# A change to a kernel

A Trainium2 kernel in raw Bass. Each change is traced through the code before it is run; then its result is given, and at the end why.

## The inputs

From the reference program:

~~~python
kernel_name = 'mk_xattn_ffn_d1_seqx_r4_9c85bd'
~~~

The reference program's inputs, by name, type and shape:

~~~text
x: float32 [8, 512, 256]
ctx_1024: float32 [8, 512, 256]
L0_xattn_Wq: float32 [256, 256]
L0_xattn_Wkv: float32 [256, 512]
L0_xattn_Wo: float32 [256, 256]
L0_xattn_rel_bias: float32 [32, 16]
L0_ffn_gate_weight: float32 [32, 256]
L0_ffn_e_score_correction_bias: float32 [32]
L0_ffn_experts_gate_up: float32 [32, 256, 256]
L0_ffn_experts_down: float32 [32, 256, 128]
L0_ffn_shared_gate_w: float32 [256, 256]
L0_ffn_shared_up_w: float32 [256, 256]
L0_ffn_shared_down_w: float32 [256, 256]
~~~

## The kernel

This version passes the check below. Parts that the changes do not touch are left out, as marked.

~~~python
import numpy as np
import concourse.bass as bass
import concourse.mybir as mybir
from contextlib import ExitStack
F32 = mybir.dt.float32
BF16 = mybir.dt.bfloat16
I32 = mybir.dt.int32
U32 = mybir.dt.uint32
ALU = mybir.AluOpType
ACT = mybir.ActivationFunctionType
X = mybir.AxisListType.X
P = 128
B, S, E = 8, 512, 256
H, D = 16, 16
TB = S // P
# ... lines 16 to 21 left out
def runs(pairs_):
    first = [i for i in pairs_ if i - 1 not in pairs_]
    last = [i for i in pairs_ if i + 1 not in pairs_]
    return [(2 * pairs_.index(i), 2 * i, 2 * (j - i + 1)) for i, j in zip(first, last)]
# ... lines 26 to 39 left out
CH = 2 * TB * 4
ON_POOL = [2 * (k // 8) + k % 2 in POOL_PAIRS for k in range(CH)]
NS = H * TB
NE, TOPK, NG, TOPG, SCALE = 32, 6, 8, 4, 2.5
# ... lines 44 to 49 left out
NY = TOPK * B * S
SENT = -1e30
class Count:
    def __init__(self, sem, per=1, ahead=2):
        self.sem, self.per, self.ahead = sem, per, ahead
    def value(self, n, part=None):
        return (n + self.ahead) * self.per + (self.per if part is None else part)
def stand_alone(eng, passed):
    eng.sem_inc(passed, 1)
def build(nc, a, out):
    ctx = ExitStack()
    counts = []
    def sem(name):
        return ctx.enter_context(nc.semaphore(name))
    def count(name, per=1, ahead=2):
        c = Count(sem(name), per, ahead)
        counts.append(c)
        return c
    def dram(name, shape, dt):
        return nc.dram_tensor(name, shape, dt, kind="Internal").ap()
    with ctx:
        sc = dict(
# ... lines 72 to 76 left out
            negmax=dram("negmax", [B, 3, NS, P], BF16),
# ... lines 78 to 83 left out
        c1, c2 = project_counts(count, sem), attend_counts(count, sem)
        c3, c4, c5 = route_counts(count, sem), expert_counts(count, sem), combine_counts(count, sem)
        with ExitStack() as held:
            ident = held.enter_context(nc.sbuf_tensor("ident", [P, P], F32))
            identb = held.enter_context(nc.sbuf_tensor("identb", [P, P], BF16))
# ... lines 89 to 96 left out
            project(nc, a, sc, counts, sem, c1, c2, passed, ident, identb, near, weights[:, 0:2 * TB * S], qs, ks)
            with nc.sbuf_tensor("acc", [P, B, TB, E], F32) as acc:
                attend(nc, a, sc, c2, c3, passed, ident, identb, near, nearb, qs, ks, tiles, weights, c4["weights"], spare, acc, ready)
                experts(nc, a, sc, c4, c5, passed, ident, tiles, weights, acc, ready)
                combine(nc, a, sc, c5, passed, ident, acc, weights, out)
class Tables:
    def __init__(self, es, nc, a, sc, sem, ident, identb, banks, small, diagonals, rest, parts):
        def sb(name, shape, dt=F32):
            return es.enter_context(nc.sbuf_tensor("tb_" + name, shape, dt))
        self.a, self.sc, self.ident, self.identb = a, sc, ident, identb
        self.loaded, self.dve, self.pe, self.act, self.out = (sem("tb_" + n) for n in ("loaded", "dve", "pe", "act", "out"))
        self.rel, self.relmax, self.relT = sb("rel", [H, BUCKETS]), sb("relmax", [H, 1]), sb("relT", [BUCKETS, H])
        self.oh_diag, self.oh_far = sb("oh_diag", [BUCKETS, DIAG]), sb("oh_far", [BUCKETS, TB * S])
        self.ediag, self.krows32 = sb("ediag", [H, DIAG]), sb("krows32", [KS - ROW_MAX, S])
        self.krows16 = sb("krows16", [KS - ROW_MAX, S], BF16)
# ... lines 112 to 114 left out
    def load(self, sp):
        for dst, src in ((self.ident, "eye"), (self.rel, "rel_bias"), (self.oh_diag, "onehot_diag"), (self.oh_far, "onehot_far"),
# ... lines 117 to 128 left out
    def less_max(self, v):
        dve = self.dve
        v.wait_ge(self.loaded, 80)
        v.tensor_copy(self.identb[:, :], self.ident[:, :]).then_inc(dve, 1)
# ... lines 133 to 137 left out
    def split_far(self, v):
        dve, fparts, frest = self.dve, self.fparts, self.frest
        v.wait_ge(self.pe, 3)
        for k in range(TB):
            at = slice(k * S, (k + 1) * S)
            v.tensor_copy(fparts[:, 0, at], self.pf[k]).then_inc(dve, 1)
        v.wait_ge(dve, 4 + TB)
        for k in range(TB):
            at = slice(k * S, (k + 1) * S)
# ... lines 147 to 154 left out
    def diagonals_out(self, s):
        s.wait_ge(self.pe, 2)
        s.copy(self.ediag[:, :], self.pd).then_inc(self.act, 1)
    def products(self, t):
        t.wait_ge(self.dve, 3)
        t.transpose(self.pt, self.frest[:, 0, 0:BUCKETS], self.ident[0:H, 0:H]).then_inc(self.pe, 1)
# ... lines 161 to 167 left out
def project_counts(count, sem):
    return dict(
        weights=sem("pr_weights"), near_in=sem("pr_near_in"), half=sem("pr_half"),
        x_in=[count(f"pr_x_in{u}", 16) for u in range(2)], c_in=[count(f"pr_c_in{u}", 16) for u in range(2)],
        parts_out=[count(f"pr_parts_out{u}", 16) for u in range(2)], v_out=[count(f"pr_v_out{u}", 16) for u in range(2)],
        stats=count("pr_stats", 8), rstd=count("pr_rstd", 2), xn=count("pr_xn", TB),
        tp=count("pr_tp", 2), xnT=count("pr_xnT", 2), mm=count("pr_mm", 4), part1=count("pr_part1", 4),
        rest=count("pr_rest", 4), part2=count("pr_part2", 4), part3=count("pr_part3", 4),
        vmm=count("pr_vmm", 2), v=count("pr_v", 2),
    )
def project(nc, a, sc, counts, sem, c, c2, passed, ident, identb, near, scratch, qs, ks):
    def pair(name, shape, dt=F32):
        return [es.enter_context(nc.sbuf_tensor(f"pr_{name}{u}", shape, dt)) for u in range(2)]
    with ExitStack() as es:
# ... lines 182 to 190 left out
        tables = Tables(es, nc, a, sc, sem, ident, identb, qk, tp[1], tp[0], scratch, ks[:, 1, :, :])
# ... lines 192 to 297 left out
        def _(s):
            def xnT_out(n, u):
                for i in range(EC):
                    s.wait_ge(c["tp"].sem, c["tp"].value(n, i + 1))
                    s.wait_ge(c["mm"].sem, c["mm"].value(n - 2, 2))
                    s.copy(xnT[u][:, i, :], tp[i][:, :]).then_inc(c["xnT"].sem, 1)
            def body(n, u, it, last):
                s.wait_ge(c["parts_out"][u].sem, c["parts_out"][u].value(it - 1))
                for w in range(4 + 1):
                    if w < 4:
                        s.wait_ge(c["mm"].sem, c["mm"].value(n, w + 1))
                        s.copy(parts[u][:, w, 0, :], qk[w][:, :]).then_inc(c["part1"].sem, 1)
                    if w >= 1:
                        s.wait_ge(c["rest"].sem, c["rest"].value(n, w))
                        s.copy(parts[u][:, w - 1, 1, :], rest[(w - 1) % 2][:, :]).then_inc(c["part2"].sem, 1)
                s.wait_ge(c["v_out"][u].sem, c["v_out"][u].value(it - 1))
                for i in range(2):
                    s.wait_ge(c["vmm"].sem, c["vmm"].value(n, i + 1))
                    s.copy(vt[u][:, :, 2 * i:2 * i + 2, :],
# ... lines 317 to 327 left out
        def _(t_):
            def transposes(n, u):
                for i in range(EC):
                    t_.wait_ge(c["xn"].sem, c["xn"].value(n))
                    t_.wait_ge(c["xnT"].sem, c["xnT"].value(n - 1, i + 1))
                    for t in range(TB):
                        last = t_.transpose(tp[i][:, t * P:(t + 1) * P], xn[u][:, t, i * P:(i + 1) * P], ident[:, :])
# ... lines 335 to 361 left out
            t_.wait_ge(tables.dve, FAR_READ)
            t_.wait_ge(c["weights"], 32)
            with t_.Fori(0, B // 2 - 1) as it:
                for u in range(2):
                    body(it * 2 + u, u, it, False)
            body(B - 2, 0, B // 2 - 1, False)
            body(B - 1, 1, B // 2 - 1, True)
def attend_counts(count, sem):
    return dict(
        once=sem("at_once"), rows=sem("at_rows"), raw_in=sem("at_raw_in"), near=sem("at_near"), near_rest=sem("at_near_rest"),
# ... lines 372 to 378 stand in the diff
    )
NH2 = NS // 2
CATCH_UP = 4
def score_tiles(k, first):
    if not first:
        return [(1, 2 * k), (1, 2 * k + 1)]
    if k < CATCH_UP:
        return [(0, NS - 4 * (CATCH_UP - k) + i) for i in range(4)]
# ... lines 387 to 393 stand in the diff
AT_O = [14, 20, 28]
RT_ADD, RT_STATS, RT_AGGR, RT_RSTD, RT_XN, RT_XT, RT_LG = (11, 13), (12, 14), 16, 16, 18, (22, 24), 26
# ... lines 396 to 405 stand in the diff
    heads = slice(H // 2 * half, H // 2 * (half + 1))
    for i, (qi, ki) in enumerate(TERMS):
        for k, dst, part in ((0, qs, qi), (1, ks, ki)):
            src = sc["parts"][bass.ds(n, 1), k, heads.start * D:heads.stop * D, part, :].rearrange("o (h d) s -> (o d) h s", d=D)
            sp.dma_start(dst[i * D:(i + 1) * D, odd, heads, :], src).then_inc(loaded[half].sem, 16)
def near_range(kb):
    lo, hi = kb * P + NEAR_LO, kb * P + NEAR_LO + NEAR_W
    return max(lo, 0), min(hi, S), max(lo, 0) - lo
def route_counts(count, sem):
    return dict(
        once=sem("rt_once"), init=sem("rt_init"), end=sem("rt_end"), pads=sem("rt_pads"), padrow=sem("rt_padrow"),
        tab=sem("rt_tab"), tiles=sem("rt_tiles"), dummy=sem("rt_dummy"), base_out=count("rt_base_out", 16),
        scat=[count(f"rt_scat{u}", 16 * TB * TOPK, 0) for u in range(2)],
        shift=count("rt_shift", 2), stats=count("rt_stats", 8), rstd=count("rt_rstd", 2), xn=count("rt_xn", TB), tp=count("rt_tp", 2),
        xT=count("rt_xT", 2), lg=count("rt_lg"), ex=count("rt_ex", 2), r=count("rt_r", R_STEPS),
        cnt=count("rt_cnt"), up=count("rt_up", 2), silu=count("rt_silu", 2), h=count("rt_h", 4),
        dn=count("rt_dn", 2), base=count("rt_base", 2),
# ... lines 423 to 428 left out
def attend(nc, a, sc, c, r, passed, ident, identb, near, nearb, qs, ks, tiles, weights, weights_in, spare, acc, ready):
    with ExitStack() as es:
        def sb(name, shape, dt=F32):
            return es.enter_context(nc.sbuf_tensor("at_" + name, shape, dt))
        def rt(name, shape, dt=F32):
            return es.enter_context(nc.sbuf_tensor("rt_" + name, shape, dt))
        def pair(name, shape, dt=F32):
            return [rt(f"{name}{u}", shape, dt) for u in range(2)]
        def ps(name, shape, dt=F32):
            return es.enter_context(nc.psum_tensor("at_" + name, shape, dt))
        wo = sb("wo", [P, EC, E])
        vt = sb("vt", [P, TB, H, VW])
        vc = spare[:, 0:TB * E].rearrange("p (g k w) -> p g k w", g=H // 4, k=TB)
        pr = [sb(f"pr{i}", [P, 2, S]) for i in range(4)]
        o_sb = [sb(f"o_sb{i}", [P, S]) for i in range(2)]
        raw = [b[:, :, :].rearrange("p j s -> p (j s)")[:, 0:2 * NEAR_W].rearrange("p (h w) -> p h w", h=2) for b in pr[0:len(PE_PAIRS)]]
        rc = sb("rc", [P, TB, 4])
# ... lines 446 to 452 stand in the diff
        before32, half = rt("before32", [P, P]), rt("half", [P, TB])
        rows, slots = pair("rows", [P, TB, ROWW]), pair("slots", [P, TB, TOPK], U32)
        pairs = [b[:, :, E:ROWW].rearrange("p t (e c) -> p t e c", c=2) for b in rows]
        rows_i = [b[:, :, :, 1].bitcast(I32) for b in pairs]
        xT = [acc[:, n, :, :].rearrange("p t (c q) -> p c t q", c=EC) for n in range(B)]
        nmean = rt("nmean", [P, TB])
        st, mv, var, rstd = rt("st", [P, TB, 6]), rt("mv", [P, TB, 2]), rt("var", [P, TB]), rt("rstd", [P, TB])
        ex, sig, sfc = rt("ex", [P, TB, NE]), rt("sig", [P, TB, NE]), rt("sfc", [P, TB, NE])
        gmax, gtop, gleft = rt("gmax", [P, TB, NG]), rt("gtop", [P, TB, 8]), rt("gleft", [P, TB, NG])
        cand, left, top = rt("cand", [P, TB, NE + 8]), rt("left", [P, TB, NE + 8]), rt("top", [P, TB, 8])
        selb, wgt = rt("selb", [P, TB + 1, NE], BF16), rt("wgt", [P, TB, NE + 1])
        wsum, winv = rt("wsum", [P, TB]), rt("winv", [P, TB])
        carry, key, ktop = rt("carry", [P, NE]), rt("key", [P, TB, NE]), rt("ktop", [P, TB, 8])
        first_row, nil = rt("first_row", [P, NE]), rt("nil", [P, NE])
        h = [pr[u] for u in range(2)]
        sg = [pr[2 + u][:, 0, :] for u in range(2)]
        padrow, padidx = rt("padrow", [P, ROWW]), rt("padidx", [P, NE], I32)
        held, ends, ntile, nti = rt("held", [P, NE]), rt("ends", [P, NE]), rt("ntile", [P, NE]), rt("nti", [P, NE], I32)
        index, ind, ind2 = rt("index", [P, 2]), rt("ind", [P, 2, NE]), rt("ind2", [P, 2, NE])
        ring = rt("ring", [P, YR])
        num, start, tab_i = rt("num", [P, 2]), rt("start", [P, 2]), rt("tab_i", [P, 3, 2], I32)
        sp_ = [ps(f"s{i}", [P, S]) for i in range(3)]
# ... lines 475 to 481 stand in the diff
        up, down = [(st_[0], st_[1]), (st_[2], sp_[0])], [b[:, :].rearrange("p (t e) -> p t e", e=E) for b in sp_[1:3]]
        block = es.enter_context(nc.Block())
        x_rows = a["x"].rearrange("(b t p) e -> b p t e", b=B, t=TB)
        pieces = [("up", 0, 0), ("up", 0, 1)]
        for n in range(1, B):
            pieces += [("up", n, 0), ("down", n - 1, 0), ("up", n, 1), ("down", n - 1, 1)]
        pieces += [("down", B - 1, 0), ("down", B - 1, 1)]
        def pad(eng, experts):
            with eng.Fori(experts.start // 4, experts.stop // 4) as e4:
                for e in range(4):
                    at = eng.value_load(padidx[0:1, bass.ds(e4 * 4 + e, 1)], min_val=0, max_val=PADS - P)
                    eng.dma_start(sc["slots"][bass.ds(at, P), :], padrow[:, :]).then_inc(r["pads"], 16)
# ... lines 494 to 500 stand in the diff
                sp.dma_start(qs[ROW_MAX:ROW_FAR, n % 2, H // 2 * i:H // 2 * (i + 1), :].rearrange("t h s -> t (h s)"),
                             sc["negmax"][n:n + 1, :, NH2 * i:NH2 * (i + 1)].rearrange("o t c q -> (o t) (c q)")).then_inc(c["nm_in"][i].sem, 16)
            def values_in(n):
                sp.dma_start(vc[:, :, :, :], sc["v"][n]).then_inc(c["v_in"].sem, 16)
            def residual(n):
                sp.wait_ge(c["x1_out"].sem, c["x1_out"].value(n - 2))
                sp.wait_ge(r["xn"].sem, r["xn"].value(n - 2))
                sp.dma_start(x1[n % 2][:, :, :], x_rows[n]).then_inc(c["res"].sem, 16)
            def store(n):
                sp.wait_ge(c["x1"].sem, c["x1"].value(n))
# ... lines 511 to 518 left out
            for dst_, src in ((gate, a["gateT"].rearrange("(c p) e -> p c e", p=P)), (wsh, a["shared"]), (wsd, a["shared_dn"]),
                              (ebias, a["ebias"].to_broadcast([P, NE])),
                              (regions, a["regions"]), (before32, a["before"])):
                sp.dma_start(dst_[tuple(slice(None) for _ in dst_.shape)], src).then_inc(r["once"], 16)
            for n in range(B):
# ... lines 524 to 533 left out
                if n + 2 < B:
                    sp.wait_ge(c["st"].sem, c["st"].value(n, CH))
# ... lines 536 to 540 left out
            for i in range(B):
                part = slice(i * (NE // B * WE), (i + 1) * (NE // B * WE))
# ... lines 543 to 548 left out
            sp.wait_ge(r["end"], T_LAST)
            sp.dma_start(sc["tiletab"].rearrange("w p c -> p w c"), tab_i[:, :, :]).then_inc(r["tab"], 16)
            pad(sp, range(NE // 2))
            sp.wait_ge(r["tab"], 16)
            sp.dma_start(tiles[:, :, :], sc["tiletab"].rearrange("w p c -> (w p c)").rearrange("(o w i) -> o w i", o=1, w=3)).then_inc(r["tiles"], 16)
            pad(sp, range(NE // 2, NE))
            sp.wait_ge(c["x1_out"].sem, c["x1_out"].value(B - 1))
            sp.wait_ge(r["tiles"], 16)
            sp.wait_ge(r["dummy"], 16)
            sp.wait_ge(r["pads"], 16 * NE)
        @block.vector
# ... lines 560 to 581 stand in the diff
                v.wait_ge(c["on"].sem, c["on"].value(n, g))
                v.reciprocal(rc[:, :, :], heads[:, :, :, D]).then_inc(c["rc"].sem, 1)
                v.wait_ge(c["rc"].sem, c["rc"].value(n, g + 1))
                v.wait_ge(c["onp"].sem, c["onp"].value(n - 1))
                v.tensor_tensor(on[:, :, 4 * g * D:4 * (g + 1) * D].rearrange("p t (h d) -> p t h d", d=D), heads[:, :, :, 0:D],
                                rc[:, :, :].rearrange("p t (h o) -> p t h o", o=1).to_broadcast([P, TB, 4, D]), ALU.mult).then_inc(c["on"].sem, 1)
            def add_residual(n, i):
                v.wait_ge(c["wo"].sem, c["wo"].value(n, i + 1))
                if i == 0:
                    v.wait_ge(c["res"].sem, c["res"].value(n))
                half_ = x1[n % 2][:, 2 * i:2 * i + 2, :]
                v.tensor_add(half_, mp[:, :, :].rearrange("p a b -> p (a b)").rearrange("p (t e) -> p t e", e=E), half_).then_inc(c["x1"].sem, 1)
# ... lines 594 to 611 left out
            def choose(b):
# ... lines 613 to 645 left out
                step(lambda: v.memset(top[:, :, TOPK:8], SENT))
# ... lines 647 to 658 left out
                assert done[0] == R_CHOSEN, done
# ... lines 660 to 662 left out
                step(*[lambda t=t: v.tensor_tensor_scan(rows_i[u][:, t, :], m_sel[:, t * NE:(t + 1) * NE], first_row[:, :],
                                                        float(b * S * TOPK + t * TOPK), ALU.add, ALU.add) for t in range(TB)])
# ... lines 665 to 667 left out
                assert done[0] == R_COUNTED, done
# ... lines 669 to 671 left out
                step(lambda: v.tensor_scalar(slots[u][:, :, :], ktop[:, :, 0:TOPK], -1.0, None, ALU.add))
                assert done[0] == R_STEPS, done
            def tables():
# ... lines 675 to 690 left out
                step(lambda: v.tensor_tensor(ind[:, :, :], i3(index[:, :]), e3(ends[:, :]), ALU.is_ge))
# ... lines 692 to 696 left out
                step(lambda: v.tensor_sub(start[:, :], index[:, :], start[:, :]))
                step(lambda: v.tensor_scalar(start[:, :], start[:, :], float(P), None, ALU.mult))
                step(lambda: v.scalar_tensor_tensor(start[:, :], num[:, :], float(REG), start[:, :], ALU.mult, ALU.add))
                step(lambda: v.tensor_scalar(tab_i[:, 0, :], start[:, :], float(PADS), None, ALU.min))
                step(lambda: v.tensor_scalar(ready[:, :], ring[:, :], ends[:, NE - 1:NE], None, ALU.add))
                step(lambda: v.tensor_scalar(ready[:, :], ready[:, :], 3, None, ALU.logical_shift_right))
                step(lambda: v.tensor_scalar(ready[:, :], ready[:, :], 1.0, 16.0, ALU.max, ALU.mult))
                assert done[0] == T_LAST and YR == 8
            choices = {}
            def choosing(b, steps):
                if b not in choices:
                    choices[b] = choose(b)
                for _ in range(steps):
                    next(choices[b], None)
# ... lines 711 to 718 stand in the diff
                        for ahead, j in score_tiles(k, first):
# ... lines 720 to 727 stand in the diff
                        if k in RT_ADD:
                            add_residual(n - 1, RT_ADD.index(k))
                        if k in RT_STATS:
                            at = 2 * RT_STATS.index(k)
                            stats(n - 1, range(at, at + 2))
                        if k == RT_AGGR:
                            aggregate(n - 1)
                        if k in RT_CHOOSE:
                            choosing(n - 1, RT_CHOOSE[k])
                    if n >= 2:
                        if k in RT_CHOOSE_ON:
# ... lines 739 to 741 left out
            def tail():
                for k in range(len(pieces) + 1):
# ... lines 744 to 749 left out
                    if k in TAIL_WO:
                        add_residual(B - 1, TAIL_WO.index(k))
                    if k == TAIL_STATS:
                        stats(B - 1, range(2))
                        stats(B - 1, range(2, TB))
                        aggregate(B - 1)
                    if k in TAIL_CHOOSE:
                        choosing(B - 1, min(TAIL_CHOOSE_STEPS, 14 - TAIL_CHOOSE_STEPS * TAIL_CHOOSE.index(k)))
                    if k == TAIL_COUNT_LAST:
                        choosing(B - 1, 4)
                        tables()
                    if k >= 1:
                        what, b, i = pieces[k - 1]
                        if what == "up":
# ... lines 764 to 771 stand in the diff
            v.tensor_copy(before[:, :], before32[:, :]).then_inc(r["init"], 1)
            v.tensor_scalar(carry[:, :], regions[:, :], 1.0, None, ALU.add).then_inc(r["init"], 1)
            v.wait_ge(r["init"], 13)
            for n in range(B):
                batch(n)
            tail()
        @block.scalar
        def _(s):
            def exp(n, k):
                s.wait_ge(c["pv"].sem, c["pv"].value(n, (k - 4) // 2 + 1))
# ... lines 782 to 784 left out
                    s.activation(pr[k % 4][:, j, :], st_[m % 3][:, :], ACT.Exp).then_inc(c["ex"].sem, 1)
            def o_out(n, g):
                s.wait_ge(c["pv"].sem, c["pv"].value(n, 4 * g + 4))
                s.wait_ge(c["op"].sem, c["op"].value(n, g - 1))
                s.copy(o_sb[g % 2][:, :], op[:, :]).then_inc(c["o"].sem, 1)
            def v_out(n, g):
                if g == 0:
                    s.wait_ge(c["v_in"].sem, c["v_in"].value(n))
                s.copy(vt[:, :, 4 * g:4 * g + 4, 0:D], vc[:, g, :, :].rearrange("p k (h d) -> p k h d", d=D)).then_inc(c["v"].sem, 1)
            def onT_out(n, i):
# ... lines 795 to 804 stand in the diff
                    if b >= 2:
                        s.wait_ge(r["scat"][b % 2].sem, r["scat"][b % 2].value(b // 2 - 1))
                s.activation(rows[b % 2][:, t, 0:E], x1[b % 2][:, t, :], ACT.Identity, bias=nmean[:, t:t + 1],
                             scale=rstd[:, t:t + 1]).then_inc(r["xn"].sem, 1)
            def xT_out(b, i):
                s.wait_ge(r["tp"].sem, r["tp"].value(b, i + 1))
                s.copy(xT[b][:, i, :, :], mp[:, :, :]).then_inc(r["xT"].sem, 1)
            def logits_exp(b):
                s.wait_ge(r["lg"].sem, r["lg"].value(b))
                s.wait_ge(r["r"].sem, r["r"].value(b - 1, 1))
# ... lines 815 to 821 left out
            def shared_out(b, i):
                s.wait_ge(r["dn"].sem, r["dn"].value(b, i + 1))
                s.copy(acc[:, b, 2 * i:2 * i + 2, :], down[i]).then_inc(r["base"].sem, 1)
            def batch(n):
                first, last = n == 0, n == B - 1
                for k in range(CH):
                    if not first:
                        if k == 2:
                            o_out(n - 1, 3)
                            v_out(n, 3)
                        if k - 1 in (AT_ON0, AT_ON1):
                            onT_out(n - 1, (AT_ON0, AT_ON1).index(k - 1))
                        if RT_XN < k <= RT_XN + TB:
                            normalise(n - 1, k - 1 - RT_XN)
                        if k - 1 in RT_XT:
                            xT_out(n - 1, RT_XT.index(k - 1))
                        if k - 1 == RT_LG:
                            logits_exp(n - 1)
                    if k in (10, 18, 26):
# ... lines 841 to 850 stand in the diff
                for k in range(len(pieces)):
                    if k in TAIL_ON:
                        onT_out(B - 1, TAIL_ON.index(k))
                    if k == TAIL_XN:
                        for t in range(TB):
                            normalise(B - 1, t)
                    if k in TAIL_XT:
                        xT_out(B - 1, TAIL_XT.index(k))
                    if k == TAIL_LG:
                        logits_exp(B - 1)
# ... lines 861 to 865 left out
            def near_part(p):
                for i in range(len(PE_PAIRS)):
                    if p:
                        s.wait_ge(c["near_rest"], (p - 1) * len(PE_PAIRS) + i + 1)
                    s.copy(nearb[:, p, 2 * i:2 * i + 2, :], raw[i]).then_inc(c["near"], 1)
            s.wait_ge(c["raw_in"], 16 * len(PE_PAIRS))
            near_part(0)
            for h_ in range(0, HP, 2):
                s.activation(near[:, h_:h_ + 2, :], near[:, h_:h_ + 2, :], ACT.Exp).then_inc(c["near"], 1)
            near_part(1)
            s.wait_ge(c["v_ones"], 2)
# ... lines 877 to 883 stand in the diff
        @block.gpsimd
        def _(g_):
            def near_bias(n, k):
                g, kb, two = k // 8, k // 2 % TB, k % 2
                lo, hi, at = near_range(kb)
                h_ = 2 * POOL_PAIRS.index(2 * g + two)
                g_.wait_ge(c["ex"].sem, c["ex"].value(n, 2 * k + 2))
                g_.tensor_tensor(pr[k % 4][:, :, lo:hi], pr[k % 4][:, :, lo:hi], near[:, h_:h_ + 2, at:at + hi - lo],
                                 ALU.mult).then_inc(c["mul"].sem, 1)
            def norm(b):
# ... lines 894 to 903 left out
            def scatter(b, i):
                t, j = i // TOPK, i % TOPK
                if i == 0:
                    g_.wait_ge(r["r"].sem, r["r"].value(b))
                    stand_alone(g_, passed)
                g_.indirect_dma_start(sc["slots"], bass.IndirectOffsetOnAxis(ap=slots[b % 2][:, t, j:j + 1], axis=0),
                                      rows[b % 2][:, t, :], None).then_inc(r["scat"][b % 2].sem, 16)
# ... lines 911 to 927 left out
            g_.iota(first_row[:, 0:1], [[0, 1]], base=-1, channel_multiplier=TB * TOPK, allow_small_or_imprecise_dtypes=True).then_inc(init, 1)
            g_.iota(index[:, :], [[1, 2]], base=0, channel_multiplier=2, allow_small_or_imprecise_dtypes=True).then_inc(init, 1)
            g_.iota(ring[:, :], [[-1, YR]], base=YR - 1, channel_multiplier=0, allow_small_or_imprecise_dtypes=True).then_inc(init, 1)
            g_.wait_ge(init, 11)
            near_rest(1)
            g_.memset(padrow[:, E:ROWW].rearrange("p (e c) -> p e c", c=2)[:, :, 1].bitcast(I32), 1 << 20).then_inc(r["padrow"], 1)
            g_.wait_ge(c["near"], NEAR_DONE)
            for n in range(B):
                for k in range(CH):
                    if ON_POOL[k]:
# ... lines 938 to 947 stand in the diff
                if i == 6:
                    norm(B - 1)
                scatter(B - 2, i)
            for i in range(TB * TOPK):
                scatter(B - 1, i)
            for u in range(2):
                g_.wait_ge(r["scat"][u].sem, r["scat"][u].value(B // 2 - 1))
        @block.tensor
        def _(t):
            def scores(n, j):
                h_, qb = j // TB, j % TB
                if j == 0 or j >= 3:
                    t.wait_ge(c["mx"].sem, c["mx"].value(n, max(j - 2, 0)))
                if j in (0, NH2):
                    stack = c["stack"][j // NH2]
                    t.wait_ge(stack.sem, stack.value(n))
                t.matmul(sp_[j % 3][:, :], qs[0:KQ, n % 2, h_, qb * P:(qb + 1) * P], ks[0:KQ, n % 2, h_, :], start=True, stop=True).then_inc(c["s"].sem, 1)
            def chunk(n, k, between):
                g, kb, two = k // 8, k // 2 % TB, k % 2
                if k in (0, CH // 2):
                    nm_in = c["nm_in"][k // (CH // 2)]
                    t.wait_ge(nm_in.sem, nm_in.value(n))
                for j in range(2):
# ... lines 971 to 978 left out
                    if not ON_POOL[k]:
                        lo, hi, at = near_range(kb)
                        for p in range(3):
                            last = t.matmul(st_[m % 3][:, lo:hi], identb[:, :], nearb[:, p, 2 * PE_PAIRS.index(2 * g + two) + j, at:at + hi - lo],
# ... lines 983 to 998 left out
            def o_back(n, g, misc_free):
                t.wait_ge(c["o"].sem, c["o"].value(n, g + 1))
                misc_free()
                for q in range(TB):
                    last = t.transpose(mp[:, q, :], o_sb[g % 2][:, q * P:(q + 1) * P], ident[:, :])
                last.then_inc(c["op"].sem, 1)
            def on_back(n, i):
# ... lines 1006 to 1009 left out
                for q in range(TB):
                    last = t.transpose(mp[:, q, :], on[:, q, i * P:(i + 1) * P], ident[:, :])
                last.then_inc(c["onp"].sem, 1)
            def project_out(n, i):
                if i == 0:
                    t.wait_ge(c["onT"].sem, c["onT"].value(n))
                else:
                    t.wait_ge(c["x1"].sem, c["x1"].value(n, 1))
                out = mp[:, :, :].rearrange("p a b -> p (a b)")
                for q in range(2):
                    for i2 in range(EC):
                        last = t.matmul(out[:, q * E:(q + 1) * E], onT[:, i2, (2 * i + q) * P:(2 * i + q + 1) * P], wo[:, i2, :],
# ... lines 1022 to 1033 stand in the diff
                    misc_free()
                else:
                    t.wait_ge(r["xT"].sem, r["xT"].value(b, 1))
                for q in range(TB):
                    last = t.transpose(mp[:, q, :], rows[b % 2][:, q, i * P:(i + 1) * P], ident[:, :])
                last.then_inc(r["tp"].sem, 1)
            def logits(b):
                t.wait_ge(r["xT"].sem, r["xT"].value(b))
                for q in range(TB):
                    for i in range(EC):
                        last = t.matmul(m_lg[:, q, :], xT[b][:, i, q, :], gate[:, i, :], start=(i == 0), stop=(i == EC - 1))
                last.then_inc(r["lg"].sem, 1)
            def count(b, misc_free):
                t.wait_ge(r["r"].sem, r["r"].value(b, R_SELECTED))
                misc_free()
                t.matmul(m_sel, identb[:, :], selb[:, 0:TB, :], start=True, stop=True)
                t.matmul(m_cnt, before[:, :], selb[:, :, :], start=True, stop=False)
                for q in range(TB):
                    last = t.matmul(m_cnt[:, q + 1:TB + 1, :], ones[:, :], selb[:, q:q + 1, :].to_broadcast([P, TB - q, NE]),
                                    start=False, stop=(q == TB - 1))
                last.then_inc(r["cnt"].sem, 1)
# ... lines 1055 to 1068 left out
            def batch(n):
                first, last = n == 0, n == B - 1
                def counted():
                    t.wait_ge(r["r"].sem, r["r"].value(n - 2, R_COUNTED))
                for k in range(CH):
                    todo = [] if last else score_tiles(k, first)
                    def one():
                        if todo:
                            ahead, j = todo.pop(0)
                            scores(n + ahead, j)
                    chunk(n, k, one)
                    one()
                    if k == 1 and not first:
                        values(n - 1, CH // 2 - 1)
                    if k % 2 and k >= 3:
                        values(n, (k - 3) // 2)
# ... lines 1085 to 1091 stand in the diff
                            o_back(n - 1, 3, lambda: (t.wait_ge(c["nmT"].sem, c["nmT"].value(n)),
                                                      t.wait_ge(c["on"].sem, c["on"].value(n - 1, 3))))
                        if k in (AT_ON0, AT_ON1):
                            on_back(n - 1, (AT_ON0, AT_ON1).index(k))
                        if k in (AT_WO0, AT_WO1):
                            project_out(n - 1, (AT_WO0, AT_WO1).index(k))
                        if k in RT_XT:
                            rows_back(n - 1, RT_XT.index(k), lambda: t.wait_ge(c["on"].sem, c["on"].value(n, 2)))
                        if k == RT_LG:
                            logits(n - 1)
                    if n >= 2 and k == RT_COUNT:
                        count(n - 2, lambda: t.wait_ge(c["on"].sem, c["on"].value(n, 1)))
                    if k == AT_MAX_BACK and not last:
                        maxima_back(n + 1, 0, counted if n >= 2 else lambda: t.wait_ge(c["on"].sem, c["on"].value(n, 1)))
                    if k in AT_O:
                        g = AT_O.index(k)
                        def read():
                            if g == 0 and first:
                                t.wait_ge(c["nmT"].sem, c["nmT"].value(n))
# ... lines 1111 to 1117 stand in the diff
                                t.wait_ge(c["on"].sem, c["on"].value(n, g))
                            else:
                                t.wait_ge(r["ex"].sem, r["ex"].value(n - 1))
                        o_back(n, g, read)
            def tail():
                values(B - 1, CH // 2 - 1)
                t.wait_ge(c["ex"].sem, c["ex"].value(B - 1))
                t.wait_ge(c["mx"].sem, c["mx"].value(B - 1))
                for k in range(len(pieces)):
                    if k == TAIL_O:
                        o_back(B - 1, 3, lambda: t.wait_ge(c["on"].sem, c["on"].value(B - 1, 3)))
                    if k in TAIL_ON:
                        on_back(B - 1, TAIL_ON.index(k))
                    if k == TAIL_COUNT:
                        count(B - 2, lambda: t.wait_ge(c["onT"].sem, c["onT"].value(B - 1)))
                    if k in TAIL_WO:
                        if k == TAIL_WO[0]:
                            t.wait_ge(r["r"].sem, r["r"].value(B - 2, R_COUNTED))
                        project_out(B - 1, TAIL_WO.index(k))
                    if k in TAIL_XT:
                        rows_back(B - 1, TAIL_XT.index(k), lambda: t.wait_ge(c["x1"].sem, c["x1"].value(B - 1)))
                    if k == TAIL_LG:
                        logits(B - 1)
                    if k == TAIL_COUNT_LAST:
                        count(B - 1, lambda: t.wait_ge(r["ex"].sem, r["ex"].value(B - 1)))
# ... lines 1143 to 1147 left out
            for j in range(NH2):
# ... lines 1149 to 1152 left out
            maxima_back(0, 0, lambda: None)
            for j in range(NH2, NS - 4 * CATCH_UP):
# ... lines 1155 to 1162 left out
def expert_counts(count, sem):
    def each(name, per=1, ahead=2, ring=2):
        return [count(f"ex_{name}{u}", per, ahead) for u in range(ring)]
# ... lines 1166 to 1170 left out
def result_rows(sc):
    return sc["y"].rearrange("(n p t j) e -> n p t (j e)", t=TB, j=TOPK, p=P)
def result_buffers(weights):
    return [weights[:, u * TB * TOPK * E:(u + 1) * TB * TOPK * E].rearrange("p (t j e) -> p t j e", t=TB, j=TOPK) for u in range(CR)]
def load_results(sp, sc, c, y, n):
    for k, tiles in zip(c["y_in"][n % CR], (slice(0, TB // 2), slice(TB // 2, TB))):
        sp.dma_start(y[n % CR][:, tiles, :, :].rearrange("p t j e -> p t (j e)"), result_rows(sc)[n, :, tiles]).then_inc(k.sem, 16)
def experts(nc, a, sc, c, c5, passed, ident, tiles, weights, acc, ready):
    with ExitStack() as es:
        def ring(k, name, shape, dt=F32):
            return [es.enter_context(nc.sbuf_tensor(f"ex_{name}{u}", shape, dt)) for u in range(k)]
        def banks(name):
            return [es.enter_context(nc.psum_tensor(f"ex_{name}{u}", [P, 512], F32)) for u in range(2)]
# ... lines 1184 to 1213 left out
        def _(sp):
# ... lines 1215 to 1218 left out
            def body(u, it, at, first, last):
                if first and u < B:
# ... lines 1221 to 1232 left out
        def _(g):
            def body(u, it, at, first, last):
# ... lines 1235 to 1242 left out
        def _(s):
            def hT_out(v, at, first):
                s.wait_ge(step("ht", v).sem, at("ht", v))
                if not (first and v < 2):
                    s.wait_ge(step("dn", v - 2).sem, at("dn", v - 2))
                s.copy(hT[v % 2][:, :], hp[v % 2][:, 0:P]).then_inc(step("hT", v).sem, 1)
            def xT_out(v, at):
                s.wait_ge(step("tp", v).sem, at("tp", v))
                s.copy(xT[v % 2][:, :, :], tp_[v % 2]).then_inc(step("xT", v).sem, 1)
            def body(u, it, at, first, last):
# ... lines 1253 to 1256 left out
                if u or not first:
                    hT_out(u - 1, at, first)
# ... lines 1259 to 1263 left out
        def _(v):
# ... lines 1265 to 1276 left out
            def body(u, it, at, first, last):
                w = u - 2
                choice(it * U + u, u, at, not first)
                v.wait_ge(step("silu", u).sem, at("silu", u))
                v.tensor_tensor(h[u % 2][:, :], sg[u % 2][:, :], up_[u % 2][:, 1, :], ALU.mult).then_inc(step("h", u).sem, 1)
                if w >= 0 or not first:
                    weigh(w, at, not first or w >= YR)
                if last:
                    part = slice(u % 2 * TB // 2, (u % 2 + 1) * TB // 2)
# ... lines 1286 to 1291 left out
        def _(t):
            def x_back(v, at):
                t.wait_ge(step("x_in", v).sem, at("x_in", v))
                for i in range(EC):
                    last = t.transpose(tp_[v % 2][:, i, :], x[v % U][:, i * P:(i + 1) * P], ident[:, :])
# ... lines 1297 to 1299 left out
            def down(v, at, w, first):
                t.wait_ge(step("hT", v).sem, at("hT", v))
                if not (first and v < 2):
# ... lines 1303 to 1306 left out
            def h_back(v, at):
                t.wait_ge(step("h", v).sem, at("h", v))
                t.transpose(hp[v % 2][:, 0:P], h[v % 2][:, :], ident[:, :]).then_inc(step("ht", v).sem, 1)
            def body(u, it, at, first, last):
# ... lines 1311 to 1318 left out
                if u or not first:
                    h_back(u - 1, at)
                if u >= 2 or not first:
                    if u < 2:
                        held[u - 2] = weights_of(it * U + (u - 2))
                    down(u - 2, at, held[u - 2], first)
# ... lines 1325 to 1335 left out
def combine_counts(count, sem):
    return dict(y_in=[[count(f"co_y_in{u}{i}", 16) for i in range(2)] for u in range(CR)], out=sem("co_out"),
                add=count("co_add", ADDS), rest=count("co_rest", 2))
ADDS = CV + 2
def combine(nc, a, sc, c, passed, ident, acc, weights, out):
    U = CR
    with ExitStack() as es:
# ... lines 1343 to 1359 left out
        def _(v):
            for n in range(B):
# ... lines 1362 to 1368 left out
                for half in range(2):
                    at = slice(half * TB // 2, (half + 1) * TB // 2)
# ... lines 1371 to 1373 left out
        def _(t):
            for n in range(B):
# ... lines 1376 to 1379 left out
                for half in range(2):
                    for j in range(CV, TOPK):
                        mm = t.matmul(rest[n % 2][half][:, :], ident[:, :], y[n % U][:, 2 * half:2 * half + 2, j, :], start=(j == CV), stop=(j == TOPK - 1))
                    mm.then_inc(c["rest"].sem, 1)
def shape_constants():
# ... lines 1385 to 1393 left out
    return dict(
        eye=np.eye(P, dtype=np.float32), onehot_diag=onehot_diag, onehot_far=onehot_far, krows=krows,
        before=np.triu(np.ones((P, P), np.float32), 1),
        regions=np.broadcast_to(np.arange(NE, dtype=np.float32)[None, :] * REG, (P, NE)).copy(),
# ... lines 1398 to 1424 left out
~~~

## The check

Each version is built for the chip and then run in the instruction-level simulator with its race detector on. The run must end, and the outputs must be finite and agree with the reference within bounds. A version can fail by a data race, a semaphore race, a deadlock, NaN or inf, wrong values, a read of memory that it has not written, or a refusal by the build. The simulator fills memory that was never written with NaN and refuses most reads of bytes that still belong to an earlier tile.

## Change 1, to the kernel above

~~~diff
--- before.py
+++ after.py
@@ -372,7 +372,7 @@
         stack=[count(f"at_stack{i}", 16 * 2 * len(TERMS)) for i in range(2)], res=count("at_res", 16), x1_out=count("at_x1_out", 16),
         nm_out=[count(f"at_nm_out{i}", 16) for i in range(2)], nm_in=[count(f"at_nm_in{i}", 16) for i in range(2)],
         v_in=count("at_v_in", 16), v=count("at_v", H // 4), v_ones=sem("at_v_ones"),
-        s=count("at_s", NS), mx=count("at_mx", NS, 3), nm=count("at_nm", 10), nmp=count("at_nmp", 2), nmT=count("at_nmT", 2),
+        s=count("at_s", NS), mx=count("at_mx", NS, 3), nmp=count("at_nmp", 2), nmT=count("at_nmT", 8),
         st=count("at_st", 2 * CH), ex=count("at_ex", 2 * CH), mul=count("at_mul", sum(ON_POOL)), pv=count("at_pv", CH // 2),
         o=count("at_o", 4), op=count("at_op", 4), rc=count("at_rc", 4), on=count("at_on", 4),
         onp=count("at_onp", EC), onT=count("at_onT", EC), wo=count("at_wo", 2), x1=count("at_x1", 2),
@@ -387,7 +387,7 @@
     if k < CH // 2:
         return [(1, j) for j in range(*(NH2 * (k + i - CATCH_UP) // (CH // 2 - CATCH_UP) for i in range(2)))]
     return [(1, 2 * k), (1, 2 * k + 1)]
-AT_MAX, AT_MAX_BACK = CH // 2 - 1, CH // 2 + 2
+AT_MAX_BACK = CH // 2 + 2
 def second_half_at(first):
     return (CATCH_UP, CATCH_UP + 1, CATCH_UP + 2) if first else (0, 2, 3)
 AT_O_LAST, AT_ON0, AT_ON1, AT_WO0, AT_WO1 = 4, 6, 8, 10, 12
@@ -396,10 +396,7 @@
 RT_CHOOSE = {28: 1, 30: 1, 31: 1}
 RT_CHOOSE_ON = {1: 2, 2: 1, 3: 1, 4: 2, 6: 1, 7: 1, 8: 2, 9: 1}
 RT_COUNT, RT_KEYS, RT_SCATTER = 16, (18, 19), 20
-RT_SCATTERS = [k for k in range(RT_SCATTER, CH) if k not in (23, 27)]
-RT_FIRST = len(RT_SCATTERS)
-RT_SCATTERS_ON = [k for k in range(17) if k not in (3, 8, 13)]
-assert RT_FIRST + len(RT_SCATTERS_ON) == TB * TOPK
+RT_FIRST = CH - RT_SCATTER
 TAIL_O, TAIL_ON, TAIL_COUNT, TAIL_WO, TAIL_STATS, TAIL_XN, TAIL_XT, TAIL_LG = 1, (3, 4), 5, (6, 7), 8, 10, (11, 12), 13
 TAIL_CHOOSE_ON, TAIL_CHOOSE, TAIL_CHOOSE_STEPS, TAIL_COUNT_LAST = {0: 4, 1: 3, 2: 2, 3: 2}, range(14, 18), 4, 18
 def load_stacks(sp, sc, qs, ks, loaded, n, odd, half):
@@ -446,7 +443,7 @@
         on = spare[:, TB * E:2 * TB * E].rearrange("p (t e) -> p t e", e=E)
         onT = sb("onT", [P, EC, S])
         x1 = [sb(f"x1_{u}", [P, TB, E]) for u in range(2)]
-        nm, nmr, nmb, nmT = sb("nm", [P, NS]), sb("nmr", [P, 2, NS]), sb("nmb", [P, 3, NS], BF16), sb("nmT", [NH2, 2, 3, P], BF16)
+        nm, nmT = sb("nm", [P, NS]), sb("nmT", [NH2, 2, 3, P], BF16)
         gate, wsh, wsd = rt("gate", [P, EC, NE]), rt("wsh", [P, EC, 2 * SI]), rt("wsd", [P, SI // P, E])
         ebias, regions = rt("ebias", [P, NE]), rt("regions", [P, NE])
         before, ones = rt("before", [P, P], BF16), rt("ones", [P, P], BF16)
@@ -475,7 +472,6 @@
         st_ = [ps(f"st{i}", [P, S]) for i in range(3)]
         op = ps("o", [P, S])
         mp = ps("m", [P, TB, P])
-        mpb = mp[:, :, :].rearrange("p a b -> p (a b)").bitcast(BF16)
         flat_m = mp[:, :, :].rearrange("p a b -> p (a b)")
         m_lg, m_cnt = flat_m[:, 0:TB * NE].rearrange("p (t e) -> p t e", e=NE), flat_m[:, 0:(TB + 1) * NE].rearrange("p (t e) -> p t e", e=NE)
         m_sel = flat_m[:, 2 * P:3 * P]
@@ -494,7 +490,7 @@
         @block.sync
         def _(sp):
             def maxima(n, i):
-                sp.wait_ge(c["nmT"].sem, c["nmT"].value(n, i + 1))
+                sp.wait_ge(c["nmT"].sem, c["nmT"].value(n, 4 * (i + 1)))
                 sp.dma_start(sc["negmax"][n:n + 1, :, NH2 * i:NH2 * (i + 1)].rearrange("o t c q -> (o c) t q"),
                              nmT[:, i, :, :]).then_inc(c["nm_out"][i].sem, 16)
                 sp.wait_ge(c["nm_out"][i].sem, c["nm_out"][i].value(n))
@@ -560,22 +556,20 @@
         def _(v):
             def row_max(n, j):
                 v.wait_ge(c["s"].sem, c["s"].value(n, j + 1))
-                if j == 0:
-                    v.wait_ge(c["nm"].sem, c["nm"].value(n - 1))
+                if j % NH2 == 0:
+                    v.wait_ge(c["nmp"].sem, c["nmp"].value(n - 1, j // NH2 + 1))
                 v.reduce_max(nm[:, j:j + 1], sp_[j % 3][:, :], X, negate=True).then_inc(c["mx"].sem, 1)
             def split_max(n, i):
-                k, at = c["nm"], slice(NH2 * i, NH2 * (i + 1))
-                v.wait_ge(c["mx"].sem, c["mx"].value(n, NH2 * (i + 1)))
-                v.wait_ge(c["nmp"].sem, c["nmp"].value(n - 1, i + 1))
-                v.tensor_copy(nmb[:, 0, at], nm[:, at]).then_inc(k.sem, 1)
-                v.wait_ge(k.sem, k.value(n, 5 * i + 1))
-                v.tensor_sub(nmr[:, 0, at], nm[:, at], nmb[:, 0, at]).then_inc(k.sem, 1)
-                v.wait_ge(k.sem, k.value(n, 5 * i + 2))
-                v.tensor_copy(nmb[:, 1, at], nmr[:, 0, at]).then_inc(k.sem, 1)
-                v.wait_ge(k.sem, k.value(n, 5 * i + 3))
-                v.tensor_sub(nmr[:, 1, at], nmr[:, 0, at], nmb[:, 1, at]).then_inc(k.sem, 1)
-                v.wait_ge(k.sem, k.value(n, 5 * i + 4))
-                v.tensor_copy(nmb[:, 2, at], nmr[:, 1, at]).then_inc(k.sem, 1)
+                k, whole, left_ = c["nmT"], mp[0:NH2, 0, :], mp[0:NH2, 1, :]
+                v.wait_ge(c["nmp"].sem, c["nmp"].value(n, i + 1))
+                v.wait_ge(c["nm_out"][i].sem, c["nm_out"][i].value(n - 1))
+                v.tensor_copy(nmT[:, i, 0, :], whole).then_inc(k.sem, 1)
+                v.wait_ge(k.sem, k.value(n, 4 * i + 1))
+                v.tensor_sub(left_, whole, nmT[:, i, 0, :]).then_inc(k.sem, 1)
+                v.wait_ge(k.sem, k.value(n, 4 * i + 2))
+                v.tensor_copy(nmT[:, i, 1, :], left_).then_inc(k.sem, 1)
+                v.wait_ge(k.sem, k.value(n, 4 * i + 3))
+                v.tensor_sub(nmT[:, i, 2, :], left_, nmT[:, i, 1, :]).then_inc(k.sem, 1)
             def divide(n, g):
                 v.wait_ge(c["op"].sem, c["op"].value(n, g + 1))
                 heads = mp[:, :, :].rearrange("p t (h w) -> p t h w", w=VW)
@@ -711,8 +705,10 @@
             def batch(n):
                 first, last = n == 0, n == B - 1
                 for k in range(CH):
-                    if k == second_half_at(first)[0]:
+                    if k == second_half_at(first)[2]:
                         split_max(n, 1)
+                    if not last and k == AT_MAX_BACK + 1:
+                        split_max(n + 1, 0)
                     if n >= 2 and k == RT_COUNT + 1:
                         choosing(n - 2, 2)
                     if not last:
@@ -720,8 +716,6 @@
                             row_max(n + ahead, j)
                     if k - 1 in AT_O:
                         divide(n, AT_O.index(k - 1))
-                    if not last and k == AT_MAX:
-                        split_max(n + 1, 0)
                     if n >= 1:
                         if k == AT_O_LAST + 1:
                             divide(n - 1, 3)
@@ -764,8 +758,9 @@
                             gate_hidden(b, i)
             for j in range(NH2):
                 row_max(0, j)
-            split_max(0, 0)
             for j in range(NH2, NS - 4 * CATCH_UP):
+                if j == NH2 + 2:
+                    split_max(0, 0)
                 row_max(0, j)
             v.wait_ge(r["init"], 11)
             v.wait_ge(r["once"], 6 * 16)
@@ -795,10 +790,6 @@
                 s.wait_ge(c["onp"].sem, c["onp"].value(n, i + 1))
                 s.wait_ge(c["wo"].sem, c["wo"].value(n - 1))
                 s.copy(onT[:, i, :], mp[:, :, :].rearrange("p a b -> p (a b)")).then_inc(c["onT"].sem, 1)
-            def nmT_out(n, i):
-                s.wait_ge(c["nmp"].sem, c["nmp"].value(n, i + 1))
-                s.wait_ge(c["nm_out"][i].sem, c["nm_out"][i].value(n - 1))
-                s.copy(nmT[:, i, :, :].rearrange("c t q -> c (t q)"), mpb[0:NH2, 0:3 * P]).then_inc(c["nmT"].sem, 1)
             def normalise(b, t):
                 if t == 0:
                     s.wait_ge(r["shift"].sem, r["shift"].value(b))
@@ -841,10 +832,6 @@
                         o_out(n, (10, 18, 26).index(k))
                         if not last:
                             v_out(n + 1, (10, 18, 26).index(k))
-                    if k == second_half_at(first)[2]:
-                        nmT_out(n, 1)
-                    if not last and k == AT_MAX_BACK + 1:
-                        nmT_out(n + 1, 0)
                     exp(n, k)
             def tail():
                 o_out(B - 1, 3)
@@ -877,7 +864,6 @@
             for g in range(4):
                 v_out(0, g)
             near_part(2)
-            nmT_out(0, 0)
             for n in range(B):
                 batch(n)
             tail()
@@ -938,10 +924,10 @@
                         near_bias(n, k)
                     if n >= 1 and k == RT_RSTD:
                         norm(n - 1)
-                    if n >= 3 and k in RT_SCATTERS_ON:
-                        scatter(n - 3, RT_FIRST + RT_SCATTERS_ON.index(k))
-                    if n >= 2 and k in RT_SCATTERS:
-                        scatter(n - 2, RT_SCATTERS.index(k))
+                    if n >= 3 and k < TB * TOPK - RT_FIRST:
+                        scatter(n - 3, RT_FIRST + k)
+                    if n >= 2 and k >= RT_SCATTER:
+                        scatter(n - 2, k - RT_SCATTER)
             for i in range(RT_FIRST, TB * TOPK):
                 scatter(B - 3, i)
             for i in range(TB * TOPK):
@@ -1022,12 +1008,10 @@
                                         start=(i2 == 0), stop=(i2 == EC - 1))
                 last.then_inc(c["wo"].sem, 1)
             def maxima_back(n, i, misc_free):
-                t.wait_ge(c["nm"].sem, c["nm"].value(n, 5 * (i + 1)))
+                t.wait_ge(c["mx"].sem, c["mx"].value(n, NH2 * (i + 1)))
                 misc_free()
                 stand_alone(t, passed)
-                for p in range(3):
-                    last = t.transpose(mpb[0:NH2, p * P:(p + 1) * P], nmb[:, p, NH2 * i:NH2 * (i + 1)], identb[:, :])
-                last.then_inc(c["nmp"].sem, 1)
+                t.transpose(mp[0:NH2, 0, :], nm[:, NH2 * i:NH2 * (i + 1)], ident[:, :]).then_inc(c["nmp"].sem, 1)
             def rows_back(b, i, misc_free):
                 if i == 0:
                     t.wait_ge(r["xn"].sem, r["xn"].value(b))
@@ -1085,7 +1069,7 @@
                     while todo:
                         one()
                     if k == second_half_at(first)[1]:
-                        maxima_back(n, 1, lambda: t.wait_ge(c["nmT"].sem, c["nmT"].value(n, 1)) if first else
+                        maxima_back(n, 1, lambda: t.wait_ge(c["nmT"].sem, c["nmT"].value(n, 4)) if first else
                                     t.wait_ge(c["on"].sem, c["on"].value(n - 1, 3)))
                     if not first:
                         if k == AT_O_LAST:
@@ -1111,7 +1095,7 @@
                             elif g == 0:
                                 t.wait_ge(c["x1"].sem, c["x1"].value(n - 1))
                             elif g == 1 and not last:
-                                t.wait_ge(c["nmT"].sem, c["nmT"].value(n + 1, 1))
+                                t.wait_ge(c["nmT"].sem, c["nmT"].value(n + 1, 4))
                             elif g == 1:
                                 counted()
                             elif first:
~~~

### Trace

1. Hunks in order.
 - Counts: `nm` (10 per batch) goes, and `nmT` goes from 2 to 8 per batch.
 - Constants: `AT_MAX` goes, the scatter lists go, and `RT_FIRST = CH - RT_SCATTER`.
 - Buffers: `nmr`, `nmb` and the view `mpb` go. `nm` and `nmT` stay.
 - Sync: `maxima` waits `nmT` part 4(i+1).
 - Vector: `row_max` waits `nmp` at j = 0 and j = NH2. `split_max` reads `mp[0:NH2, 0, :]`, writes `mp[0:NH2, 1, :]` and `nmT`, and is called at other places.
 - Scalar: `nmT_out` and its three calls go.
 - Pool: scatter placement.
 - Tensor: `maxima_back` makes one fp32 transpose of `nm`. Two bank waits go from part 1 to part 4.

2. Numbers. NS = 64, NH2 = 32, CH = 32, `AT_MAX_BACK` = 18. `nmT` rises 4 for half 0 and 4 for half 1, which gives parts 4 and 8. `maxima` waits 4 and 8. The bank waits for half 0 use 4. The waits `c["nmT"].value(n)` without a part mean all 8: `o_back(n - 1, 3)` and g == 0 with `first`. The internal waits are 4i+1, 4i+2 and 4i+3, each after exactly that many increments. The units agree in every printed use.

3. Legality. The transpose takes `nm[:, 32i:32i+32]`, fp32 [128, 32], with fp32 `ident` [128, 128], into fp32 [32, 128] of PSUM. That fits the shape rule and keeps the dtype. `tensor_sub(left_, whole, nmT[:, i, 0, :])` has one PSUM input and one SBUF input, both starting at partition 0. The Trainium skill, on PSUM, allows VectorE one tensor input from PSUM and wants 4-byte writes there; `left_` is fp32. The bf16 outputs go to SBUF. The last `tensor_sub` rounds straight to bf16, which gives the same number as fp32 subtraction followed by a copy.

4. Same-engine hazards in `split_max`. Does each read wait for its producer? Op 2 reads `nmT` part 0 after 4i+1. Op 3 reads `left_` after 4i+2. Op 4 reads `left_` and part 1 after 4i+3. The vector page warns that DRAIN does not cover such reads; here semaphores do.

5. What went with the scalar copies? `nmT_out` carried waits on `nmp` and `nm_out(n - 1)`. Both stand at the head of `split_max`, so DMA reads of the previous `nmT` half finish before the overwrite. The old `split_max` waited `mx`; that now stands in `maxima_back` as `mx.value(n, NH2 * (i + 1))`, so the PE reads `nm` only after 32 or 64 maxima have completed.

6. Overwriting `nm`. `row_max(n, 0)` waits `nmp(n-1, 1)` and `row_max(n, 32)` waits `nmp(n-1, 2)`, the transposes that read those halves. For n = 0 they are 2+1 = 3 and 2+2 = 4, against a start level of 2*2 = 4, so both pass. Half 1 written while half 0 is transposed touches other columns.

7. Preamble deadlock? The PE issues scores 0..31, then `maxima_back(0, 0)` waiting for 32 maxima, then scores 32 onward. Vector does row maxima 0..31, then 32 and 33, then `split_max(0, 0)` waiting `nmp` = 5. Scores 32 and 33 need mx parts 30 and 31, both present. The PE may stall at score 35 (part 33) or later, but `maxima_back` lies before that. No cycle.

8. Batch 0. Vector k = 0..3 takes maxima 48..63. At k = 4 it starts batch 1's j = 0, with `nmp(0, 1)` long done. The PE's `maxima_back(0, 1)` stands at k = 5, needing mx(0, 64) and nmT(0, 4), both earlier on vector. Vector's `split_max(0, 1)` is at the head of k = 6, after all the row maxima that the PE's k = 5 scores need. j = 32 of batch 1 comes at k = 16.

9. Middle batch n. The PE at k = 2 runs `maxima_back(n, 1)` after on(n-1, 3), which vector gives at k = 29 of the previous batch. Vector waits at the head of k = 3. The PE at k = 18 runs `maxima_back(n+1, 0)`, needing mx(n+1, 32) (j = 31 at vector k = 15) and R_COUNTED of n-2. Vector passes `choosing(n - 2, 2)` at k = 17 before its k = 19 wait. Which step index is R_COUNTED lies partly in omitted lines, but the former scheme needed R_COUNTED before the same PE point, and the printed `RT_KEYS` (18, 19) leaves the final key steps. Could R_COUNTED be reached only by a key step at k = 19? The assertion on it stands immediately after the scans over `m_sel`. `RT_CHOOSE` gives three steps, `RT_CHOOSE_ON` thirteen, k = 17 two, and the keys come after. The tail has four per call after its last count: two counting and two keys. Thus R_COUNTED is met by k = 17 or 18 at the latest.

10. Bank `mp`. Are all earlier users finished before the transpose and before vector's write to `left_`? Half 1 waits on(n-1, 3) after o_back g = 2, which had waited `r["ex"]` or the first-batch `on`. Half 0 waits on(n, 1) or counted. Vector writes only after `nmp`, so it inherits those. Later PE users: g = 1 at k = 20 waits nmT(n+1, 4), issued by vector at k = 19; `o_back(n-1, 3)` at k = 4 waits all 8; g = 0 of batch 0 at k = 14 waits all 8. `maxima_back(0, 1)` waits 4. Op 4 is the last access to the bank, so these cover it.

11. Last batch. n = 7: `split_max(7, 1)` at k = 3 and no half 0. g = 1 takes `counted`. This is consistent.

12. Scatter. `RT_FIRST` = 12 and TB*TOPK = 24. Batch n at k = 20..31 does indices 0..11 of n-2, and the next batch at k = 0..11 does 12..23. Each index occurs once. The tail does 12..23 of batch 5, then batches 6 and 7. `scatter` index 0 still waits `r["r"].value(b)` at k = 20; vector's k = 19 needs the PE's k = 18 and its k = 19 scores, which need Pool's products from earlier chunks, so no cycle. Scalar reuses `rows` after `scat(b//2 - 1)`; those end at k = 11, before k = 19.

13. Names. `nmb`, `nmr`, `mpb`, `AT_MAX`, `RT_SCATTERS` and `c["nm"]` have no printed use left. Space only shrinks. Scalar no longer touches `nmT`, so above its start level the `nmT` semaphore has one incrementing engine.

14. Weighing. No fault found. The riskiest access is vector's write of `left_` in the shared bank `mp`. It is opened by `v.wait_ge(c["nmp"]...)` and closed by the part-4 and full `nmT` waits before the next PE use. The forecast is that the version passes; the residual risk is in omitted lines.

Verdict before the run: it passes the check (chance of passing: 88 in 100).

### Result

The version passed the check. It also gave the right result on a Trainium2 chip.

## Why change 1 passed

A near version deadlocked:

~~~text
DeadlockException: Deadlock detected!
simulate(): machine quiescent with 24 timeline(s) still parked — deadlock:
  core 0 I-1071: parked on SemWait { wait: SyncWait { sync_type: semaphore, id: 143, ant_name: Some("at_nmT"), wait_mode: sem_ge_imm, wait_value: Some(24), wait_reg: None }, receive_overhead_ns: 0 }
  core 0 I-1693: parked on SemWait { wait: SyncWait { sync_type: semaphore, id: 142, ant_name: Some("at_nmp"), wait_mode: sem_ge_imm, wait_value: Some(6), wait_reg: None }, receive_overhead_ns: 7 }
[cut]
~~~

From that version to this one:

~~~diff
--- before.py
+++ after.py
@@ -557,6 +557,6 @@
             def row_max(n, j):
                 v.wait_ge(c["s"].sem, c["s"].value(n, j + 1))
-                if j == 0:
-                    v.wait_ge(c["nmp"].sem, c["nmp"].value(n - 1))
+                if j % NH2 == 0:
+                    v.wait_ge(c["nmp"].sem, c["nmp"].value(n - 1, j // NH2 + 1))
                 v.reduce_max(nm[:, j:j + 1], sp_[j % 3][:, :], X, negate=True).then_inc(c["mx"].sem, 1)
             def split_max(n, i):
~~~

The easiest place to break is the guard on overwriting `nm`. `row_max` must not write a half before the transpose in `maxima_back` has read it. In batch 0, vector starts `row_max(1, 0)` at k = 4, while tensor runs `maxima_back(0, 1)` only after the scores of k = 5.

The near version waited `c["nmp"].value(n - 1)` at j = 0. For n = 1 that is (0 + 2) * 2 + 2 = 6, the increment of `maxima_back(0, 1)`. Tensor cannot get there: the k = 5 scores are j = 2, 3, 4, and score 3 waits `c["mx"].value(1, 1)`, which `row_max(1, 0)` itself must give. The parked wait on `at_nmp` for 6 is likely this one. The wait on `at_nmT` for 24 = 2 * 8 + 8 is likely sync's `maxima(0, 1)`, a victim, because `split_max(0, 1)` comes at k = 6. The message names no engines.

`if j % NH2 == 0` with part `j // NH2 + 1` asks for 5 at j = 0, already given before the batches by `maxima_back(0, 0)`. It asks for 6 only at j = 32, vector's k = 16. Each half thus waits for its own reader. This rule comes from the code: no engine may wait for an increment that lies, on another engine's queue, behind a wait for an increment that the first engine gives only after its own wait.

The trace in hindsight. The forecast was right. Steps 6 and 8 decided it: the two per-half waits, and "with `nmp(0, 1)` long done" at k = 4. They show the wait is met, though they do not spell out the cycle that a whole-batch wait would close. Step 14 ranked the `left_` write in `mp` as riskiest; the near version failed at the `nm` guard instead.

Step 9 is false in "`RT_CHOOSE_ON` thirteen": 2+1+1+2+1+1+2+1 is 11, so 3 + 11 = 14 steps, as the printed 14 in `tail` agrees. Its "immediately after the scans over `m_sel`" is not supported either: lines 665 to 667, left out, stand between the scans and the assertion. Its bound on `R_COUNTED` rested on left-out lines and inference. The pass settles that doubt as to deadlock. The reported chip run gave the right result as well.

To carry over. When the reader of an SBUF buffer is split into halves placed at different points, and the later half's reader sits behind scores that need the waiting engine's own increment, make the overwrite wait for the same half only; run the first batch by hand to see whether it does.
